# A change to a kernel

A Trainium2 kernel in Tile. Each change is traced through the code before it is run; then its result is given, and at the end why.

## The inputs

The reference program's inputs, by name, type and shape:

~~~text
x: float32 [16, 128, 256]
ctx_2048: float32 [16, 128, 256]
mask_BxS2_if1: int32 [16, 128]
L0_attn_W_to_kv: float32 [64, 256]
L0_attn_W_compress: float32 [32, 64]
L0_attn_ln_gamma: float32 [32]
L0_attn_ln_beta: float32 [32]
L0_attn_W_q_comp: float32 [32, 32]
L0_attn_W_kv_comp: float32 [64, 32]
L0_attn_W_comp2lat: float32 [64, 32]
L0_attn_W_out_res: float32 [256, 64]
L0_attn_b_out_res: float32 [256]
L0_xattn_w_q: float32 [256, 256]
L0_xattn_w_k: float32 [64, 256]
L0_xattn_w_v: float32 [64, 256]
L0_xattn_w_o: float32 [256, 256]
L0_xattn_b_o: float32 [256]
L0_ffn_gate_weight: float32 [32, 256]
L0_ffn_gate_up_proj: float32 [32, 192, 256]
L0_ffn_down_proj: float32 [32, 256, 96]
~~~

## The kernel

This version passes the check below.

~~~python
from contextlib import ExitStack
import numpy as np
import concourse.bass as bass
import concourse.tile as tile
from concourse import mybir
from concourse._compat import with_exitstack
F32 = mybir.dt.float32
I32 = mybir.dt.int32
AF = mybir.ActivationFunctionType
ALU = mybir.AluOpType
AX = mybir.AxisListType
PSUM = bass.MemoryType.PSUM
P = 128
B = 16
D = 256
KC = D // P
NG = 4
GB = B // NG
GT = GB * P
DC = 32
NH, NKV, HG, HD = 32, 8, 4, 8
NE, FF, TOPK = 32, 96, 8
THRESHOLD = 0.8
EPS = 1e-5
BIG = 3.0e38
EXPERT_PARTS = [slice(0, 4), slice(4, 12), slice(12, 22), slice(22, 32)]
C_COS, C_SIN, C_CAUSAL, C_IDENT, C_BM4, C_BM8, C_END = 0, 128, 256, 384, 512, 516, 520
@with_exitstack
def decoder_layer(
    ctx: ExitStack,
    tc: tile.TileContext,
    x: bass.AP,
    ctx_t: bass.AP,
    mask: bass.AP,
    w_kv: bass.AP,
    w_comp_t: bass.AP,
    ln_gb: bass.AP,
    w_qkv_t: bass.AP,
    w_c2l: bass.AP,
    w_res_t: bass.AP,
    b_res: bass.AP,
    xw_q_t: bass.AP,
    xw_k_t: bass.AP,
    xw_v_t: bass.AP,
    xw_o_t: bass.AP,
    xb_o: bass.AP,
    gate_t: bass.AP,
    w_gu_t: bass.AP,
    w_dn_t: bass.AP,
    table: bass.AP,
    out: bass.AP,
):
    nc = tc.nc
    const = ctx.enter_context(tc.tile_pool(name="const", bufs=1))
    small = ctx.enter_context(tc.tile_pool(name="small", bufs=4))
    work = ctx.enter_context(tc.tile_pool(name="work", bufs=2))
    tab = const.tile([P, C_END], F32, tag="tab", name="tab")
    nc.sync.dma_start(out=tab, in_=table)
    ident = tab[:, C_IDENT : C_IDENT + P]
    causal01 = tab[:, C_CAUSAL : C_CAUSAL + P]
    bm4 = tab[:, C_BM4 : C_BM4 + 4]
    bm8 = tab[:, C_BM8 : C_BM8 + 4]
    xres = const.tile([P, B, D], F32, tag="xres", name="xres")
    for g in range(NG):
        nc.sync.dma_start(
            out=xres[:, g * GB : (g + 1) * GB, :],
            in_=x[g * GT : (g + 1) * GT, :].rearrange("(b p) d -> p b d", p=P),
        )
    def load(shape, src, name, eng=nc.scalar):
        t = const.tile(shape, F32, tag=name, name=name)
        eng.dma_start(out=t, in_=src)
        return t
    wkv = load([64, D], w_kv, "wkv")
    wct = load([64, DC], w_comp_t, "wct")
    gb = load([P, 2], ln_gb, "gb")
    wqkv = load([P, 96], w_qkv_t, "wqkv")
    wc2l = load([64, P], w_c2l, "wc2l")
    wrt = load([64, D], w_res_t, "wrt")
    bres = load([P, D], b_res.partition_broadcast(P), "bres")
    xwq = load([P, KC, D], xw_q_t.rearrange("(c p) f -> p c f", p=P), "xwq")
    xwk = load([P, KC, D], xw_k_t.rearrange("(c p) f -> p c f", p=P), "xwk")
    xwv = load([P, KC, 64], xw_v_t.rearrange("(c p) f -> p c f", p=P), "xwv")
    xwo = load([P, KC, D], xw_o_t.rearrange("(c p) f -> p c f", p=P), "xwo")
    xbo = load([P, D], xb_o.partition_broadcast(P), "xbo")
    gate = load([P, KC, NE], gate_t.rearrange("(c p) f -> p c f", p=P), "gate")
    wgu = const.tile([P, KC, NE, 2 * FF], F32, tag="wgu", name="wgu")
    mhalf = const.tile([P, GB], F32, tag="mhalf", name="mhalf")
    nc.vector.memset(mhalf, -0.5)
    cmask = const.tile([P, P], F32, tag="cmask", name="cmask")
    nc.vector.tensor_scalar(cmask, causal01, -1.0e30, None, ALU.mult)
    xmask = const.tile([P, B, P], F32, tag="xmask", name="xmask")
    with tc.tile_pool(name="mload", bufs=1) as mp:
        mi = mp.tile([P, B, P], I32, name="mi")
        nc.scalar.dma_start(out=mi.rearrange("p b s -> p (b s)"), in_=mask.partition_broadcast(P))
        nc.vector.tensor_scalar(xmask, mi, 0, None, ALU.is_equal)
    nc.vector.tensor_tensor(
        xmask, xmask, causal01.unsqueeze(1).to_broadcast([P, B, P]), ALU.max
    )
    some = const.tile([P, B], F32, tag="some", name="some")
    nc.vector.tensor_reduce(some, xmask, AX.X, ALU.min)
    nc.vector.tensor_scalar(some, some, 1.0, None, ALU.is_lt)
    nc.vector.tensor_scalar(xmask, xmask, -BIG, None, ALU.mult)
    xn3t = const.tile([P, KC, B * P], F32, tag="xn3t", name="xn3t")
    comb = const.tile([P, B, NE], F32, tag="comb", name="comb")
    def rstd_of(var, name):
        ve = small.tile([P, GB], F32, tag="ve", name=f"ve_{name}")
        nc.vector.tensor_scalar(ve, var, EPS, None, ALU.add)
        rs = small.tile([P, GB], F32, tag="rs", name=f"rs_{name}")
        nc.gpsimd.tensor_tensor(rs, ve, mhalf, ALU.pow)
        return rs
    def normalise(dst, src, width, name):
        st = small.tile([P, GB, 6], F32, tag="st", name=f"st_{name}")
        mv = small.tile([P, GB, 2], F32, tag="mv", name=f"mv_{name}")
        for j in range(GB):
            nc.vector.bn_stats(st[:, j, :], src[:, j, :])
            nc.vector.bn_aggr(mv[:, j, :], st[:, j, :])
        rs = rstd_of(mv[:, :, 1], name)
        for j in range(GB):
            nc.vector.tensor_scalar(
                dst[:, j, :], src[:, j, :], mv[:, j, 0:1], rs[:, j : j + 1],
                ALU.subtract, ALU.mult,
            )
    def normalised_t(dst, g, ps_pool, name):
        xn = work.tile([P, GB, D], F32, tag="xn", bufs=1, name=f"xn_{name}")
        normalise(xn, xres[:, g * GB : (g + 1) * GB, :], D, name)
        for c in range(KC):
            tp = ps_pool.tile([P, GT], F32, tag="pt", name=f"tp_{name}_{c}")
            for j in range(GB):
                nc.tensor.transpose(
                    tp[:, j * P : (j + 1) * P], xn[:, j, c * P : (c + 1) * P], ident
                )
            if c == 0:
                nc.scalar.copy(dst[:, c, :], tp)
            else:
                nc.vector.tensor_copy(dst[:, c, :], tp)
    with ExitStack() as actx:
        apool = actx.enter_context(tc.tile_pool(name="apool", bufs=1))
        abuf = actx.enter_context(tc.tile_pool(name="abuf", bufs=2))
        pbuf = actx.enter_context(tc.tile_pool(name="pbuf", bufs=3))
        ps = actx.enter_context(tc.tile_pool(name="ps", bufs=2, space=PSUM))
        def softmax_t(s_ps, msk, rsum, name):
            st = pbuf.tile([P, 4, P], F32, tag="sm", name=f"sm_{name}")
            nc.vector.tensor_tensor(st, s_ps, msk.unsqueeze(1).to_broadcast([P, 4, P]), ALU.add)
            nm = small.tile([P, 4], F32, tag="nm", name=f"nm_{name}")
            nc.vector.tensor_reduce(nm, st, AX.X, ALU.max, negate=True)
            pr = pbuf.tile([P, 4, P], F32, tag="pr", name=f"pr_{name}")
            for j in range(4):
                nc.scalar.activation(
                    pr[:, j, :], st[:, j, :], AF.Exp,
                    bias=nm[:, j : j + 1], accum_out=rsum[:, j : j + 1],
                )
            tp = ps.tile([P, 4, P], F32, tag="pt", name=f"ptp_{name}")
            for j in range(4):
                nc.tensor.transpose(tp[:, j, :], pr[:, j, :], ident)
            pt = pbuf.tile([P, 4, P], F32, tag="pt", name=f"pt_{name}")
            nc.vector.tensor_copy(pt, tp)
            return pt
        wcc = apool.tile([P, KC, DC], F32, tag="wcc", name="wcc")
        for c in range(KC):
            wps = ps.tile([P, DC], F32, tag="mm", name=f"wcc_ps{c}")
            nc.tensor.matmul(wps, lhsT=wkv[:, c * P : (c + 1) * P], rhs=wct, start=True, stop=True)
            nc.scalar.copy(wcc[:, c, :], wps)
        wsum = apool.tile([64, D], F32, tag="wsum", name="wsum")
        nc.vector.tensor_tensor(wsum, wkv, wrt, ALU.add)
        wf = apool.tile([P, D], F32, tag="wf", name="wf")
        wf_ps = ps.tile([P, D], F32, tag="mm", name="wf_ps")
        nc.tensor.matmul(wf_ps, lhsT=wc2l, rhs=wsum, start=True, stop=True)
        nc.scalar.copy(wf, wf_ps)
        qs = DC ** -0.5
        wr = apool.tile([P, 5, DC], F32, tag="wr", name="wr")
        H2 = DC // 2
        nc.vector.tensor_scalar(wr[:, 0, :], wqkv[:, 0:DC], qs, None, ALU.mult)
        nc.vector.tensor_scalar(wr[:, 1, 0:H2], wqkv[:, H2:DC], -qs, None, ALU.mult)
        nc.vector.tensor_scalar(wr[:, 1, H2:DC], wqkv[:, 0:H2], qs, None, ALU.mult)
        nc.vector.tensor_copy(wr[:, 2, :], wqkv[:, DC : 2 * DC])
        nc.vector.tensor_scalar(wr[:, 3, 0:H2], wqkv[:, DC + H2 : 2 * DC], -1.0, None, ALU.mult)
        nc.vector.tensor_copy(wr[:, 3, H2:DC], wqkv[:, DC : DC + H2])
        nc.vector.tensor_copy(wr[:, 4, :], wqkv[:, 2 * DC : 3 * DC])
        wbd = apool.tile([P, 5, GB, DC], F32, tag="wbd", name="wbd")
        for i in range(5):
            nc.vector.tensor_tensor(
                wbd[:, i, :, :],
                wr[:, i, :].unsqueeze(1).to_broadcast([P, GB, DC]),
                bm4.unsqueeze(2).to_broadcast([P, GB, DC]),
                ALU.mult,
            )
        def latent_attention(g):
            b0 = g * GB
            xnt = abuf.tile([P, KC, GT], F32, tag="xnt", bufs=1, name=f"xnt_{g}")
            normalised_t(xnt, g, ps, f"a{g}")
            nc.gpsimd.tensor_tensor(
                xres[:, b0 : b0 + GB, :], xres[:, b0 : b0 + GB, :],
                bres.unsqueeze(1).to_broadcast([P, GB, D]), ALU.add,
            )
            c_ps = ps.tile([P, GB, DC], F32, tag="mm", name=f"c_ps_{g}")
            for j in range(GB):
                for c in range(KC):
                    nc.tensor.matmul(
                        c_ps[:, j, :], lhsT=xnt[:, c, j * P : (j + 1) * P], rhs=wcc[:, c, :],
                        start=(c == 0), stop=(c == KC - 1),
                    )
            c_sb = abuf.tile([P, GB, DC], F32, tag="c_sb", name=f"c_sb_{g}")
            nc.scalar.copy(c_sb, c_ps)
            cn = abuf.tile([P, GB, DC], F32, tag="cn", name=f"cn_{g}")
            normalise(cn, c_sb, DC, f"c{g}")
            ct_ps = ps.tile([P, P], F32, tag="mm", name=f"ct_ps_{g}")
            nc.tensor.transpose(ct_ps, cn.rearrange("p j d -> p (j d)"), ident)
            cht = abuf.tile([P, P], F32, tag="cht", name=f"cht_{g}")
            nc.vector.tensor_scalar(cht, ct_ps, gb[:, 0:1], gb[:, 1:2], ALU.mult, ALU.add)
            qk_ps = ps.tile([P, 4, P], F32, tag="s", name=f"qk_ps_{g}")
            for i in range(4):
                nc.tensor.matmul(
                    qk_ps[:, i, :], lhsT=wbd[:, i, :, :].rearrange("p j d -> p (j d)"), rhs=cht,
                    start=True, stop=True,
                )
            v_ps = ps.tile([P, P], F32, tag="mm", name=f"lv_ps_{g}")
            nc.tensor.matmul(
                v_ps, lhsT=cht, rhs=wbd[:, 4, :, :].rearrange("p j d -> p (j d)"),
                start=True, stop=True,
            )
            lv = abuf.tile([P, P], F32, tag="lv", name=f"lv_{g}")
            nc.scalar.copy(lv, v_ps)
            rot = abuf.tile([P, 4, P], F32, tag="rot", name=f"rot_{g}")
            for i in range(4):
                trig = tab[:, C_COS : C_COS + P] if i % 2 == 0 else tab[:, C_SIN : C_SIN + P]
                nc.vector.tensor_tensor(rot[:, i, :], qk_ps[:, i, :], trig, ALU.mult)
            lq = abuf.tile([P, 2, P], F32, tag="lq", name=f"lq_{g}")
            for i in range(2):
                nc.vector.tensor_tensor(
                    lq[:, i, :], rot[:, 2 * i, :], rot[:, 2 * i + 1, :], ALU.add
                )
            kbd = abuf.tile([P, GB, P], F32, tag="kbd", name=f"lkbd_{g}")
            nc.vector.tensor_tensor(
                kbd, lq[:, 1, :].unsqueeze(1).to_broadcast([P, GB, P]),
                bm4.unsqueeze(2).to_broadcast([P, GB, P]), ALU.mult,
            )
            s_ps = ps.tile([P, 4, P], F32, tag="s", name=f"ls_ps_{g}")
            nc.tensor.matmul(
                s_ps.rearrange("p j s -> p (j s)"), lhsT=lq[:, 0, :],
                rhs=kbd.rearrange("p j s -> p (j s)"), start=True, stop=True,
            )
            rsum = small.tile([P, GB], F32, tag="lrsum", name=f"lrsum_{g}")
            pt = softmax_t(s_ps, cmask, rsum, f"l{g}")
            o_ps = ps.tile([P, P], F32, tag="o", name=f"lo_ps_{g}")
            for j in range(GB):
                nc.tensor.matmul(
                    o_ps[j * DC : (j + 1) * DC, :], lhsT=lv[:, j * DC : (j + 1) * DC],
                    rhs=pt[:, j, :], start=True, stop=True,
                )
            rinv = small.tile([P, GB], F32, tag="lrinv", name=f"lrinv_{g}")
            nc.vector.reciprocal(rinv, rsum)
            rx = abuf.tile([P, GB, DC], F32, tag="lrx", name=f"lrx_{g}")
            nc.gpsimd.tensor_copy(rx, rinv.unsqueeze(2).to_broadcast([P, GB, DC]))
            rt_ps = ps.tile([P, P], F32, tag="mm", name=f"lrt_ps_{g}")
            nc.tensor.transpose(rt_ps, rx.rearrange("p j d -> p (j d)"), ident)
            rt = abuf.tile([P, P], F32, tag="lrt", name=f"lrt_{g}")
            nc.scalar.copy(rt, rt_ps)
            on = abuf.tile([P, P], F32, tag="lon", name=f"lon_{g}")
            nc.vector.tensor_tensor(on, o_ps, rt, ALU.mult)
            for j in range(GB):
                y_ps = ps.tile([P, D], F32, tag="mm", name=f"ly_ps_{g}_{j}")
                nc.tensor.matmul(
                    y_ps, lhsT=on[j * DC : (j + 1) * DC, :], rhs=wf[j * DC : (j + 1) * DC, :],
                    start=True, stop=True,
                )
                nc.vector.tensor_tensor(xres[:, b0 + j, :], y_ps, xres[:, b0 + j, :], ALU.add)
        NVB = 2
        vbd = [
            apool.tile([P, NKV, HG, HG * HD], F32, tag=f"vbd{i}", name=f"vbd{i}")
            for i in range(NVB)
        ]
        for t in vbd:
            nc.gpsimd.memset(t, 0.0)
        def cross_attention(g):
            b0 = g * GB
            ct = abuf.tile([P, KC, GT], F32, tag="ct", name=f"ct_{g}")
            nc.sync.dma_start(
                out=ct,
                in_=ctx_t[:, g * GT : (g + 1) * GT].rearrange("(c p) t -> p c t", p=P),
            )
            kt = abuf.tile([P, 2, GT], F32, tag="kt", name=f"kt_{g}")
            for h in range(2):
                k_ps = ps.tile([P, GT], F32, tag="mm", name=f"k_ps_{g}_{h}")
                for c in range(KC):
                    nc.tensor.matmul(
                        k_ps, lhsT=xwk[:, c, h * P : (h + 1) * P], rhs=ct[:, c, :],
                        start=(c == 0), stop=(c == KC - 1),
                    )
                nc.scalar.copy(kt[:, h, :], k_ps)
            xnt = abuf.tile([P, KC, GT], F32, tag="xnt", bufs=1, name=f"xnt2_{g}")
            normalised_t(xnt, g, ps, f"b{g}")
            nc.gpsimd.tensor_tensor(
                xres[:, b0 : b0 + GB, :], xres[:, b0 : b0 + GB, :],
                xbo.unsqueeze(1).to_broadcast([P, GB, D]), ALU.add,
            )
            qt = abuf.tile([P, 2, GT], F32, tag="qt", bufs=1, name=f"qt_{g}")
            for h in range(2):
                q_ps = ps.tile([P, GT], F32, tag="mm", name=f"q_ps_{g}_{h}")
                for c in range(KC):
                    nc.tensor.matmul(
                        q_ps, lhsT=xwq[:, c, h * P : (h + 1) * P], rhs=xnt[:, c, :],
                        start=(c == 0), stop=(c == KC - 1),
                    )
                nc.scalar.mul(qt[:, h, :], q_ps, HD ** -0.5)
            for j in range(GB):
                b = b0 + j
                tok = slice(j * P, (j + 1) * P)
                v_ps = ps.tile([P, NKV, HD], F32, tag="mm", name=f"v_ps_{b}")
                for c in range(KC):
                    nc.tensor.matmul(
                        v_ps.rearrange("p k d -> p (k d)"), lhsT=ct[:, c, tok], rhs=xwv[:, c, :],
                        start=(c == 0), stop=(c == KC - 1),
                    )
                v_sb = abuf.tile([P, NKV, HD], F32, tag="v_sb", name=f"v_sb_{b}")
                nc.scalar.copy(v_sb, v_ps)
                vb = vbd[b % NVB]
                for i in range(HG):
                    nc.gpsimd.tensor_copy(vb[:, :, i, i * HD : (i + 1) * HD], v_sb)
                kbd = abuf.tile([P, 2, HG, P], F32, tag="kbd", name=f"kbd_{b}")
                for h in range(2):
                    nc.gpsimd.tensor_tensor(
                        kbd[:, h, :, :],
                        kt[:, h, tok].unsqueeze(1).to_broadcast([P, HG, P]),
                        bm8.unsqueeze(2).to_broadcast([P, HG, P]), ALU.mult,
                    )
                rsum = small.tile([P, NH], F32, tag="rsum", name=f"rsum_{b}")
                o_ps = ps.tile([P, 2, P], F32, tag="o", name=f"o_ps_{b}")
                for k in range(NKV):
                    h, r = divmod(k, 4)
                    rows = slice(32 * r, 32 * r + 32)
                    s_ps = ps.tile([P, HG, P], F32, tag="s", name=f"s_ps_{b}_{k}")
                    nc.tensor.matmul(
                        s_ps.rearrange("p i s -> p (i s)"), lhsT=qt[rows, h, tok],
                        rhs=kbd[rows, h, :, :].rearrange("p i s -> p (i s)"),
                        start=True, stop=True,
                    )
                    pt = softmax_t(
                        s_ps, xmask[:, b, :], rsum[:, k * HG : (k + 1) * HG], f"x{b}_{k}"
                    )
                    for i in range(HG):
                        nc.tensor.matmul(
                            o_ps[rows, h, :], lhsT=vb[:, k, i, :], rhs=pt[:, i, :],
                            start=(i == 0), stop=(i == HG - 1),
                        )
                rinv = small.tile([P, NH], F32, tag="rinv", name=f"rinv_{b}")
                nc.vector.tensor_scalar(rinv, rsum, some[:, b : b + 1], None, ALU.mult)
                nc.vector.reciprocal(rinv, rinv)
                nc.vector.tensor_scalar(rinv, rinv, some[:, b : b + 1], None, ALU.mult)
                rx = abuf.tile([P, NH, HD], F32, tag="rx", name=f"rx_{b}")
                nc.gpsimd.tensor_copy(rx, rinv.unsqueeze(2).to_broadcast([P, NH, HD]))
                rt_ps = ps.tile([P, 2, P], F32, tag="mm", name=f"rt_ps_{b}")
                for h in range(2):
                    nc.tensor.transpose(
                        rt_ps[:, h, :],
                        rx[:, h * 16 : (h + 1) * 16, :].rearrange("p i d -> p (i d)"), ident,
                    )
                rt = abuf.tile([P, 2, P], F32, tag="rt", name=f"rt_{b}")
                nc.scalar.copy(rt, rt_ps)
                on = abuf.tile([P, 2, P], F32, tag="on", name=f"on_{b}")
                nc.vector.tensor_tensor(on, o_ps, rt, ALU.mult)
                y_ps = ps.tile([P, D], F32, tag="mm", name=f"y_ps_{b}")
                for h in range(2):
                    nc.tensor.matmul(
                        y_ps, lhsT=on[:, h, :], rhs=xwo[:, h, :], start=(h == 0), stop=(h == 1)
                    )
                nc.vector.tensor_tensor(xres[:, b, :], y_ps, xres[:, b, :], ALU.add)
        def route(g):
            b0 = g * GB
            normalised_t(xn3t[:, :, g * GT : (g + 1) * GT], g, ps, f"f{g}")
            l_ps = ps.tile([P, GB, NE], F32, tag="mm", name=f"l_ps_{g}")
            for j in range(GB):
                for c in range(KC):
                    nc.tensor.matmul(
                        l_ps[:, j, :], lhsT=xn3t[:, c, (b0 + j) * P : (b0 + j + 1) * P],
                        rhs=gate[:, c, :], start=(c == 0), stop=(c == KC - 1),
                    )
            lw = small.tile([P, GB, NE + TOPK], F32, tag="lw", name=f"lw_{g}")
            nc.gpsimd.memset(lw, -BIG)
            nc.vector.tensor_copy(lw[:, :, 0:NE], l_ps)
            top = small.tile([P, GB, TOPK], F32, tag="top", name=f"top_{g}")
            for j in range(GB):
                nc.vector.max(top[:, j, :], lw[:, j, 0:NE])
            ex = small.tile([P, GB, NE + TOPK], F32, tag="ex", name=f"ex_{g}")
            nc.vector.tensor_tensor(
                ex[:, :, 0:NE], lw[:, :, 0:NE], top[:, :, 0:1].to_broadcast([P, GB, NE]),
                ALU.subtract,
            )
            nc.vector.tensor_tensor(
                ex[:, :, NE:], top, top[:, :, 0:1].to_broadcast([P, GB, TOPK]), ALU.subtract
            )
            nc.scalar.activation(ex, ex, AF.Exp)
            s8 = small.tile([P, GB], F32, tag="s8", name=f"s8_{g}")
            nc.vector.tensor_reduce(s8, ex[:, :, NE:], AX.X, ALU.add)
            nc.vector.reciprocal(s8, s8)
            cum = small.tile([P, GB, TOPK], F32, tag="cum", name=f"cum_{g}")
            nc.vector.tensor_tensor(
                cum, ex[:, :, NE:], s8.unsqueeze(2).to_broadcast([P, GB, TOPK]), ALU.mult
            )
            for k in range(1, TOPK):
                nc.vector.tensor_tensor(
                    cum[:, :, k : k + 1], cum[:, :, k : k + 1], cum[:, :, k - 1 : k], ALU.add
                )
            act = small.tile([P, GB, TOPK], F32, tag="act", name=f"act_{g}")
            nc.vector.memset(act, 1.0)
            nc.vector.tensor_scalar(
                act[:, :, 1:TOPK], cum[:, :, 0 : TOPK - 1], THRESHOLD, None, ALU.is_lt
            )
            rep = small.tile([P, GB, TOPK], F32, tag="rep", name=f"rep_{g}")
            nc.vector.tensor_tensor(rep, top, act, ALU.mult)
            nc.vector.tensor_scalar(act, act, BIG, -BIG, ALU.mult, ALU.add)
            nc.vector.tensor_tensor(rep, rep, act, ALU.add)
            left = small.tile([P, GB, NE + TOPK], F32, tag="left", name=f"left_{g}")
            for j in range(GB):
                nc.vector.match_replace(left[:, j, :], rep[:, j, :], lw[:, j, :], -3.2e38)
            kept = small.tile([P, GB, NE], F32, tag="kept", name=f"kept_{g}")
            nc.vector.tensor_tensor(kept, left[:, :, 0:NE], lw[:, :, 0:NE], ALU.not_equal)
            nc.vector.tensor_tensor(kept, kept, ex[:, :, 0:NE], ALU.mult)
            sk = small.tile([P, GB], F32, tag="sk", name=f"sk_{g}")
            nc.vector.tensor_reduce(sk, kept, AX.X, ALU.add)
            nc.vector.reciprocal(sk, sk)
            nc.vector.tensor_tensor(
                comb[:, b0 : b0 + GB, :], kept, sk.unsqueeze(2).to_broadcast([P, GB, NE]),
                ALU.mult,
            )
        latent_attention(0)
        for es in EXPERT_PARTS:
            nc.sync.dma_start(
                out=wgu[:, :, es, :], in_=w_gu_t[:, es, :].rearrange("(c p) e f -> p c e f", p=P)
            )
        for g in range(NG):
            cross_attention(g)
            if g + 1 < NG:
                latent_attention(g + 1)
            route(g)
    with tc.tile_pool(name="wdn", bufs=1) as wdp, tc.tile_pool(
        name="hbuf", bufs=3
    ) as hbuf, tc.tile_pool(name="ps_gu", bufs=4, space=PSUM) as ps_gu, tc.tile_pool(
        name="ps_dn", bufs=4, space=PSUM
    ) as ps_dn:
        wdn = wdp.tile([FF, NE, D], F32, tag="wdn", name="wdn")
        for es in EXPERT_PARTS:
            nc.sync.dma_start(out=wdn[:, es, :], in_=w_dn_t[:, es, :])
        def up(g, e):
            halves = []
            for half in range(2):
                t = ps_gu.tile([FF, GT], F32, tag="gu", name=f"gu_{g}_{e}_{half}")
                for c in range(KC):
                    nc.tensor.matmul(
                        t, lhsT=wgu[:, c, e, half * FF : (half + 1) * FF],
                        rhs=xn3t[:, c, g * GT : (g + 1) * GT],
                        start=(c == 0), stop=(c == KC - 1),
                    )
                halves.append(t)
            sg = hbuf.tile([FF, GT], F32, tag="sg", name=f"sg_{g}_{e}")
            nc.scalar.activation(sg, halves[0], AF.Silu)
            ht = hbuf.tile([FF, GT], F32, tag="ht", name=f"ht_{g}_{e}")
            nc.vector.tensor_tensor(ht, halves[1], sg, ALU.mult)
            return ht
        def down(g, e, ht):
            for j in range(GB):
                b = g * GB + j
                d_ps = ps_dn.tile([P, D], F32, tag="dn", name=f"dn_{g}_{e}_{j}")
                nc.tensor.matmul(
                    d_ps, lhsT=ht[:, j * P : (j + 1) * P], rhs=wdn[:, e, :], start=True, stop=True
                )
                nc.vector.scalar_tensor_tensor(
                    xres[:, b, :], d_ps, comb[:, b, e : e + 1], xres[:, b, :],
                    ALU.mult, ALU.add,
                )
        before = None
        for g in range(NG):
            for e in range(NE):
                ht = up(g, e)
                if before is not None:
                    down(*before)
                    if before[1] == NE - 1:
                        store(nc, out, xres, before[0])
                before = (g, e, ht)
        down(*before)
        store(nc, out, xres, NG - 1)
def store(nc, out, xres, g):
    nc.sync.dma_start(
        out=out[g * GT : (g + 1) * GT, :].rearrange("(b p) d -> p b d", p=P),
        in_=xres[:, g * GB : (g + 1) * GB, :],
    )
def constants():
    inv = np.float32(1.0) / np.power(
        np.float32(10000.0), np.arange(0, DC, 2, dtype=np.float32) / np.float32(DC)
    )
    freqs = np.arange(P, dtype=np.float32)[None, :] * inv.astype(np.float32)[:, None]
    freqs = np.tile(np.concatenate([freqs, freqs], axis=0), (GB, 1))
    p = np.arange(P)
    t = np.zeros((P, C_END), np.float32)
    t[:, C_COS : C_COS + P] = np.cos(freqs)
    t[:, C_SIN : C_SIN + P] = np.sin(freqs)
    t[:, C_CAUSAL : C_CAUSAL + P] = p[None, :] > p[:, None]
    t[:, C_IDENT : C_IDENT + P] = np.eye(P)
    t[:, C_BM4 : C_BM4 + 4] = (p // DC)[:, None] == np.arange(4)[None, :]
    t[:, C_BM8 : C_BM8 + 4] = ((p // HD) % HG)[:, None] == np.arange(4)[None, :]
    return t
def kernel(**inputs):
    import concourse.bacc as bacc
    from concourse.bass_utils import run_bass_kernel_spmd as run
    a = {k: np.asarray(v) for k, v in inputs.items()}
    w_k = a["L0_xattn_w_k"].reshape(NKV, 1, HD, D)
    w_k = np.broadcast_to(w_k, (NKV, HG, HD, D)).reshape(D, D)
    arrays = {
        "x": a["x"].reshape(B * P, D),
        "ctx_t": a["ctx_2048"].reshape(B * P, D).T,
        "mask": a["mask_BxS2_if1"].reshape(B * P),
        "w_kv": a["L0_attn_W_to_kv"],
        "w_comp_t": a["L0_attn_W_compress"].T,
        "ln_gb": np.tile(np.stack([a["L0_attn_ln_gamma"], a["L0_attn_ln_beta"]], 1), (GB, 1)),
        "w_qkv_t": np.tile(
            np.concatenate([a["L0_attn_W_q_comp"], a["L0_attn_W_kv_comp"]], 0).T, (GB, 1)
        ),
        "w_c2l": np.tile(a["L0_attn_W_comp2lat"], (1, GB)),
        "w_res_t": a["L0_attn_W_out_res"].T,
        "b_res": a["L0_attn_b_out_res"],
        "xw_q_t": a["L0_xattn_w_q"].T,
        "xw_k_t": w_k.T,
        "xw_v_t": a["L0_xattn_w_v"].T,
        "xw_o_t": a["L0_xattn_w_o"].T,
        "xb_o": a["L0_xattn_b_o"],
        "gate_t": a["L0_ffn_gate_weight"].T,
        "w_gu_t": a["L0_ffn_gate_up_proj"].transpose(2, 0, 1),
        "w_dn_t": a["L0_ffn_down_proj"].transpose(2, 0, 1),
        "table": constants(),
    }
    arrays = {f"in_{k}": np.ascontiguousarray(v) for k, v in arrays.items()}
    nc = bacc.Bacc("TRN2", target_bir_lowering=False, num_devices=1)
    args = [
        nc.dram_tensor(k, v.shape, mybir.dt.from_np(v.dtype), kind="ExternalInput").ap()
        for k, v in arrays.items()
    ]
    args.append(nc.dram_tensor("out", (B * P, D), F32, kind="ExternalOutput").ap())
    with tile.TileContext(nc) as tc:
        decoder_layer(tc, *args)
    r = run(nc, [arrays], core_ids=[0])
    return r.results[0]["out"].reshape(B, P, D)
~~~

## The check

Each version is built for the chip and then run in the instruction-level simulator with its race detector on. The run must end, and the outputs must be finite and agree with the reference within bounds. A version can fail by a data race, a semaphore race, a deadlock, NaN or inf, wrong values, a read of memory that it has not written, or a refusal by the build. The simulator fills memory that was never written with NaN and refuses most reads of bytes that still belong to an earlier tile. Tile gives a tile its slot at its first write; tiles of one tag take their slots in the order in which the code first writes them, while other ready work may be reordered; a deadlock over slots is found when the kernel is built.

## Change 1, to the kernel above

~~~diff
--- before.py
+++ after.py
@@ -10,6 +10,7 @@
 ALU = mybir.AluOpType
 AX = mybir.AxisListType
 PSUM = bass.MemoryType.PSUM
+DRAM = bass.MemoryType.DRAM
 P = 128
 B = 16
 D = 256
@@ -24,7 +25,16 @@
 EPS = 1e-5
 BIG = 3.0e38
 EXPERT_PARTS = [slice(0, 4), slice(4, 12), slice(12, 22), slice(22, 32)]
-C_COS, C_SIN, C_CAUSAL, C_IDENT, C_BM4, C_BM8, C_END = 0, 128, 256, 384, 512, 516, 520
+CAP = B * P
+ROWS = NE * CAP
+RW = 292
+R_TOK, R_SHARE = D, D + 1
+NX = B * P * TOPK // P
+CHUNK = 8
+NACC = 3
+C_COS, C_SIN, C_CAUSAL, C_IDENT, C_BM4, C_BM8 = 0, 128, 256, 384, 512, 516
+C_TRI, C_ONE, C_SEL, C_IOTA, C_EB = 520, 648, 776, 1288, 1416
+C_TRI32, C_JROW, C_CAND, C_P, C_JX, C_J1, C_END = 1448, 1480, 1496, 1500, 1501, 1502, 1503
 @with_exitstack
 def decoder_layer(
     ctx: ExitStack,
@@ -48,6 +58,7 @@
     w_gu_t: bass.AP,
     w_dn_t: bass.AP,
     table: bass.AP,
+    numbers: bass.AP,
     out: bass.AP,
 ):
     nc = tc.nc
@@ -66,8 +77,8 @@
             out=xres[:, g * GB : (g + 1) * GB, :],
             in_=x[g * GT : (g + 1) * GT, :].rearrange("(b p) d -> p b d", p=P),
         )
-    def load(shape, src, name, eng=nc.scalar):
-        t = const.tile(shape, F32, tag=name, name=name)
+    def load(shape, src, name, eng=nc.scalar, dtype=F32):
+        t = const.tile(shape, dtype, tag=name, name=name)
         eng.dma_start(out=t, in_=src)
         return t
     wkv = load([64, D], w_kv, "wkv")
@@ -100,8 +111,17 @@
     nc.vector.tensor_reduce(some, xmask, AX.X, ALU.min)
     nc.vector.tensor_scalar(some, some, 1.0, None, ALU.is_lt)
     nc.vector.tensor_scalar(xmask, xmask, -BIG, None, ALU.mult)
-    xn3t = const.tile([P, KC, B * P], F32, tag="xn3t", name="xn3t")
-    comb = const.tile([P, B, NE], F32, tag="comb", name="comb")
+    num = load([P, B], numbers, "num", dtype=I32)
+    dram = ctx.enter_context(tc.tile_pool(name="dram", bufs=1, space=DRAM))
+    xs = dram.tile([ROWS, RW], F32, tag="xs", name="xs")
+    acc = [dram.tile([B * P, D], F32, tag=f"acc{i}", name=f"acc{i}") for i in range(NACC)]
+    zero = const.tile([P, D], F32, tag="zero", name="zero")
+    nc.vector.memset(zero, 0.0)
+    for a in acc:
+        for b in range(B):
+            nc.sync.dma_start(out=a[b * P : (b + 1) * P, :], in_=zero)
+    before = const.tile([P, NE], F32, tag="before", name="before")
+    nc.vector.memset(before, 0.0)
     def rstd_of(var, name):
         ve = small.tile([P, GB], F32, tag="ve", name=f"ve_{name}")
         nc.vector.tensor_scalar(ve, var, EPS, None, ALU.add)
@@ -120,8 +140,9 @@
                 dst[:, j, :], src[:, j, :], mv[:, j, 0:1], rs[:, j : j + 1],
                 ALU.subtract, ALU.mult,
             )
-    def normalised_t(dst, g, ps_pool, name):
-        xn = work.tile([P, GB, D], F32, tag="xn", bufs=1, name=f"xn_{name}")
+    def normalised_t(dst, g, ps_pool, name, xn=None):
+        if xn is None:
+            xn = work.tile([P, GB, D], F32, tag="xn", bufs=1, name=f"xn_{name}")
         normalise(xn, xres[:, g * GB : (g + 1) * GB, :], D, name)
         for c in range(KC):
             tp = ps_pool.tile([P, GT], F32, tag="pt", name=f"tp_{name}_{c}")
@@ -366,12 +387,18 @@
                 nc.vector.tensor_tensor(xres[:, b, :], y_ps, xres[:, b, :], ALU.add)
         def route(g):
             b0 = g * GB
-            normalised_t(xn3t[:, :, g * GT : (g + 1) * GT], g, ps, f"f{g}")
+            row = work.tile([P, GB, RW], F32, tag="row", name=f"row_{g}")
+            xn3t = abuf.tile([P, KC, GT], F32, tag="xnt", bufs=1, name=f"xn3t_{g}")
+            normalised_t(xn3t, g, ps, f"f{g}", xn=row[:, :, 0:D])
+            nc.vector.memset(row[:, :, R_SHARE + NE :], 0.0)
+            nc.vector.tensor_copy(
+                row[:, :, R_TOK].bitcast(I32), num[:, b0 : b0 + GB]
+            )
             l_ps = ps.tile([P, GB, NE], F32, tag="mm", name=f"l_ps_{g}")
             for j in range(GB):
                 for c in range(KC):
                     nc.tensor.matmul(
-                        l_ps[:, j, :], lhsT=xn3t[:, c, (b0 + j) * P : (b0 + j + 1) * P],
+                        l_ps[:, j, :], lhsT=xn3t[:, c, j * P : (j + 1) * P],
                         rhs=gate[:, c, :], start=(c == 0), stop=(c == KC - 1),
                     )
             lw = small.tile([P, GB, NE + TOPK], F32, tag="lw", name=f"lw_{g}")
@@ -414,14 +441,48 @@
                 nc.vector.match_replace(left[:, j, :], rep[:, j, :], lw[:, j, :], -3.2e38)
             kept = small.tile([P, GB, NE], F32, tag="kept", name=f"kept_{g}")
             nc.vector.tensor_tensor(kept, left[:, :, 0:NE], lw[:, :, 0:NE], ALU.not_equal)
+            base = small.tile([P, GB, NE], F32, tag="base", name=f"base_{g}")
+            for j in range(GB):
+                nc.vector.tensor_copy(base[:, j, :], before)
+                nc.vector.tensor_tensor(before, before, kept[:, j, :], ALU.add)
+            r_ps = ps.tile([P, GB, NE], F32, tag="mm", name=f"r_ps_{g}")
+            r_all = r_ps.rearrange("p j e -> p (j e)")
+            nc.tensor.matmul(
+                r_all, lhsT=tab[:, C_TRI : C_TRI + P], rhs=kept.rearrange("p j e -> p (j e)"),
+                start=True, stop=False,
+            )
+            nc.tensor.matmul(
+                r_all, lhsT=tab[:, C_ONE : C_ONE + P], rhs=base.rearrange("p j e -> p (j e)"),
+                start=False, stop=True,
+            )
+            dst = small.tile([P, GB, NE], F32, tag="dst", name=f"dst_{g}")
+            nc.vector.tensor_tensor(
+                dst, tab[:, C_EB : C_EB + NE].unsqueeze(1).to_broadcast([P, GB, NE]), r_ps,
+                ALU.subtract,
+            )
+            nc.vector.tensor_tensor(dst, dst, kept, ALU.mult)
+            d8 = small.tile([P, GB, TOPK], F32, tag="d8", name=f"d8_{g}")
+            for j in range(GB):
+                nc.vector.max(d8[:, j, :], dst[:, j, :])
+            di = small.tile([P, GB, TOPK], I32, tag="di", name=f"di_{g}")
+            nc.vector.tensor_scalar(di, d8, -1.0, float(ROWS), ALU.mult, ALU.add)
             nc.vector.tensor_tensor(kept, kept, ex[:, :, 0:NE], ALU.mult)
             sk = small.tile([P, GB], F32, tag="sk", name=f"sk_{g}")
             nc.vector.tensor_reduce(sk, kept, AX.X, ALU.add)
             nc.vector.reciprocal(sk, sk)
             nc.vector.tensor_tensor(
-                comb[:, b0 : b0 + GB, :], kept, sk.unsqueeze(2).to_broadcast([P, GB, NE]),
-                ALU.mult,
-            )
+                row[:, :, R_SHARE : R_SHARE + NE], kept,
+                sk.unsqueeze(2).to_broadcast([P, GB, NE]), ALU.mult,
+            )
+            for j in range(GB):
+                for k in range(TOPK):
+                    sent = nc.gpsimd.indirect_dma_start(
+                        out=xs, out_offset=bass.IndirectOffsetOnAxis(ap=di[:, j, k : k + 1], axis=0),
+                        in_=row[:, j, :], in_offset=None,
+                        bounds_check=ROWS - 1, oob_is_err=False,
+                    )
+                    tc.declare_no_dep(sent.ins, group="sent", reason="rows are distinct")
+                    tc.add_to_no_dep_group("sent", sent.ins)
         latent_attention(0)
         for es in EXPERT_PARTS:
             nc.sync.dma_start(
@@ -432,52 +493,144 @@
             if g + 1 < NG:
                 latent_attention(g + 1)
             route(g)
-    with tc.tile_pool(name="wdn", bufs=1) as wdp, tc.tile_pool(
-        name="hbuf", bufs=3
-    ) as hbuf, tc.tile_pool(name="ps_gu", bufs=4, space=PSUM) as ps_gu, tc.tile_pool(
-        name="ps_dn", bufs=4, space=PSUM
-    ) as ps_dn:
-        wdn = wdp.tile([FF, NE, D], F32, tag="wdn", name="wdn")
-        for es in EXPERT_PARTS:
-            nc.sync.dma_start(out=wdn[:, es, :], in_=w_dn_t[:, es, :])
-        def up(g, e):
-            halves = []
-            for half in range(2):
-                t = ps_gu.tile([FF, GT], F32, tag="gu", name=f"gu_{g}_{e}_{half}")
-                for c in range(KC):
-                    nc.tensor.matmul(
-                        t, lhsT=wgu[:, c, e, half * FF : (half + 1) * FF],
-                        rhs=xn3t[:, c, g * GT : (g + 1) * GT],
-                        start=(c == 0), stop=(c == KC - 1),
-                    )
-                halves.append(t)
-            sg = hbuf.tile([FF, GT], F32, tag="sg", name=f"sg_{g}_{e}")
-            nc.scalar.activation(sg, halves[0], AF.Silu)
-            ht = hbuf.tile([FF, GT], F32, tag="ht", name=f"ht_{g}_{e}")
-            nc.vector.tensor_tensor(ht, halves[1], sg, ALU.mult)
-            return ht
-        def down(g, e, ht):
-            for j in range(GB):
-                b = g * GB + j
-                d_ps = ps_dn.tile([P, D], F32, tag="dn", name=f"dn_{g}_{e}_{j}")
-                nc.tensor.matmul(
-                    d_ps, lhsT=ht[:, j * P : (j + 1) * P], rhs=wdn[:, e, :], start=True, stop=True
-                )
-                nc.vector.scalar_tensor_tensor(
-                    xres[:, b, :], d_ps, comb[:, b, e : e + 1], xres[:, b, :],
-                    ALU.mult, ALU.add,
-                )
-        before = None
-        for g in range(NG):
-            for e in range(NE):
-                ht = up(g, e)
-                if before is not None:
-                    down(*before)
-                    if before[1] == NE - 1:
-                        store(nc, out, xres, before[0])
-                before = (g, e, ht)
-        down(*before)
-        store(nc, out, xres, NG - 1)
+    wdp = ctx.enter_context(tc.tile_pool(name="wdn", bufs=1))
+    hbuf = ctx.enter_context(tc.tile_pool(name="hbuf", bufs=4))
+    pp = ctx.enter_context(tc.tile_pool(name="pp", bufs=2, space=PSUM))
+    wdn = wdp.tile([FF, NE * D], F32, tag="wdn", name="wdn")
+    for es in EXPERT_PARTS:
+        nc.sync.dma_start(
+            out=wdn[:, es.start * D : es.stop * D].rearrange("p (e d) -> p e d", d=D),
+            in_=w_dn_t[:, es, :],
+        )
+    ones = tab[:, C_ONE : C_ONE + P]
+    pcol = tab[:, C_P : C_P + 1]
+    valid = wdp.tile([P, NE + NX], I32, tag="valid", name="valid")
+    n_ps = pp.tile([P, NE], F32, tag="x", name="n_ps")
+    nc.tensor.matmul(n_ps, lhsT=ones, rhs=before, start=True, stop=True)
+    nc.vector.tensor_scalar(valid[:, 0:NE], n_ps, pcol, None, ALU.is_gt)
+    c_ps = pp.tile([NE, 1], F32, tag="g", name="c_ps")
+    nc.tensor.matmul(c_ps, lhsT=before, rhs=ones[:, 0:1], start=True, stop=True)
+    np2 = wdp.tile([NE, 2], F32, tag="np2", name="np2")
+    nc.vector.tensor_copy(np2[:, 0:1], c_ps)
+    more = wdp.tile([NE, 16], F32, tag="more", name="more")
+    nc.vector.tensor_scalar(
+        more[:, 1:16], tab[0:NE, C_JROW + 1 : C_JROW + 16], np2[:, 0:1], None, ALU.is_lt
+    )
+    xt = wdp.tile([NE, 1], F32, tag="xt", name="xt")
+    nc.vector.tensor_reduce(xt, more[:, 1:16], AX.X, ALU.add)
+    t_ps = pp.tile([NE, 2], F32, tag="h", name="t_ps")
+    nc.tensor.matmul(
+        t_ps[:, 0:1], lhsT=tab[0:NE, C_TRI32 : C_TRI32 + NE], rhs=xt, start=True, stop=True
+    )
+    nc.tensor.matmul(t_ps[:, 1:2], lhsT=tab[0:NE, C_ONE : C_ONE + NE], rhs=xt, start=True, stop=True)
+    nc.vector.tensor_copy(np2[:, 1:2], t_ps[:, 0:1])
+    total = wdp.tile([NE, 1], I32, tag="total", name="total")
+    nc.vector.tensor_copy(total, t_ps[:, 1:2])
+    q_ps = pp.tile([P, 4, 2], F32, tag="y", name="q_ps")
+    for q in range(4):
+        nc.tensor.matmul(
+            q_ps[:, q, :], lhsT=tab[0:NE, C_SEL + q * P : C_SEL + (q + 1) * P], rhs=np2,
+            start=True, stop=True,
+        )
+    nq = wdp.tile([P, 4, 2], F32, tag="nq", name="nq")
+    nc.vector.tensor_copy(nq, q_ps)
+    pos = wdp.tile([P, 4], F32, tag="pos", name="pos")
+    nc.vector.tensor_scalar(
+        pos, nq[:, :, 0], tab[:, C_JX : C_JX + 1], 9999.0, ALU.is_le, ALU.mult
+    )
+    nc.vector.tensor_tensor(pos, pos, nq[:, :, 1], ALU.add)
+    nc.vector.tensor_scalar(pos, pos, tab[:, C_J1 : C_J1 + 1], None, ALU.add)
+    rem = wdp.tile([P, 4], F32, tag="rem", name="rem")
+    nc.vector.tensor_scalar(rem, nq[:, :, 0], tab[:, C_JX : C_JX + 1], None, ALU.subtract)
+    hot = wdp.tile([P, 4, NX], F32, tag="hot", name="hot")
+    for q in range(4):
+        nc.vector.tensor_scalar(
+            hot[:, q, :], tab[:, C_IOTA : C_IOTA + NX], pos[:, q : q + 1], None, ALU.is_equal
+        )
+    rb = wdp.tile([P, 4, P], F32, tag="rb", name="rb")
+    nc.vector.tensor_copy(rb, rem.unsqueeze(2).to_broadcast([P, 4, P]))
+    v_ps = pp.tile([P, NX], F32, tag="x", name="v_ps")
+    for q in range(4):
+        nc.tensor.matmul(v_ps, lhsT=rb[:, q, :], rhs=hot[:, q, :], start=(q == 0), stop=(q == 3))
+    nc.vector.tensor_scalar(valid[:, NE:], v_ps, pcol, None, ALU.is_gt)
+    w_ps = pp.tile([1, NX], F32, tag="g", name="w_ps")
+    for q in range(4):
+        nc.tensor.matmul(
+            w_ps, lhsT=tab[:, C_CAND + q : C_CAND + q + 1], rhs=hot[:, q, :],
+            start=(q == 0), stop=(q == 3),
+        )
+    lrow = wdp.tile([1, NX], I32, tag="lrow", name="lrow")
+    nc.vector.tensor_scalar(lrow, w_ps, float(P), None, ALU.mult)
+    lexp = wdp.tile([1, NX], I32, tag="lexp", name="lexp")
+    nc.vector.tensor_scalar(lexp, lrow, 11, None, ALU.logical_shift_right)
+    slot = wdp.tile([P, NE + NX], I32, tag="slot", name="slot")
+    nc.gpsimd.memset(slot, B * P)
+    wgu_flat = wgu.rearrange("p c e f -> p (c e f)")
+    def expert_tile(i, row0, e_pe, e_dve):
+        xt_ = hbuf.tile([P, RW], F32, tag="xt", bufs=6, name=f"xt_{i}")
+        nc.sync.dma_start(out=xt_, in_=xs[bass.ds(row0, P), :])
+        x_ps = pp.tile([P, KC, P], F32, tag="x", name=f"x_ps_{i}")
+        for c in range(KC):
+            nc.tensor.transpose(x_ps[:, c, :], xt_[:, c * P : (c + 1) * P], ident)
+        xT = hbuf.tile([P, KC, P], F32, tag="xT", name=f"xT_{i}")
+        nc.scalar.copy(xT, x_ps)
+        g_ps = pp.tile([P, 2 * FF], F32, tag="g", name=f"g_ps_{i}")
+        for c in range(KC):
+            nc.tensor.matmul(
+                g_ps, lhsT=xT[:, c, :],
+                rhs=wgu_flat[:, bass.ds(e_pe * (2 * FF) + c * NE * 2 * FF, 2 * FF)],
+                start=(c == 0), stop=(c == KC - 1),
+            )
+        sg = hbuf.tile([P, FF], F32, tag="sg", name=f"sg_{i}")
+        nc.scalar.activation(sg, g_ps[:, 0:FF], AF.Silu)
+        h = hbuf.tile([P, FF], F32, tag="h", name=f"h_{i}")
+        nc.vector.tensor_tensor(h, g_ps[:, FF:], sg, ALU.mult)
+        h_ps = pp.tile([FF, P], F32, tag="h", name=f"h_ps_{i}")
+        nc.tensor.transpose(h_ps, h, ident)
+        hT = hbuf.tile([FF, P], F32, tag="hT", name=f"hT_{i}")
+        nc.vector.tensor_copy(hT, h_ps)
+        y_ps = pp.tile([P, D], F32, tag="y", name=f"y_ps_{i}")
+        nc.tensor.matmul(
+            y_ps, lhsT=hT, rhs=wdn[:, bass.ds(e_pe * D, D)], start=True, stop=True
+        )
+        y = hbuf.tile([P, D], F32, tag="yo", name=f"y_{i}")
+        nc.vector.tensor_scalar(
+            y, y_ps, xt_[:, bass.ds(e_dve + R_SHARE, 1)], None, ALU.mult
+        )
+        nc.vector.copy_predicated(
+            slot[:, i : i + 1], valid[:, i : i + 1], xt_[:, R_TOK : R_TOK + 1].bitcast(I32)
+        )
+        nc.gpsimd.indirect_dma_start(
+            out=acc[i % NACC],
+            out_offset=bass.IndirectOffsetOnAxis(ap=slot[:, i : i + 1], axis=0),
+            in_=y, in_offset=None, bounds_check=B * P - 1, oob_is_err=False,
+            compute_op=ALU.add,
+        )
+    for e in range(NE):
+        expert_tile(e, e * CAP, e, e)
+    n_more = nc.values_load(total[0:1, 0:1], min_val=0, max_val=NX)
+    def chunk(c):
+        if c == NX // CHUNK:
+            return
+        with tc.If(n_more > c * CHUNK):
+            for i in range(c * CHUNK, (c + 1) * CHUNK):
+                row0 = nc.sync.value_load(lrow[0:1, i : i + 1], min_val=0, max_val=ROWS - P)
+                e_pe = nc.tensor.value_load(lexp[0:1, i : i + 1], min_val=0, max_val=NE - 1)
+                e_dve = nc.vector.value_load(lexp[0:1, i : i + 1], min_val=0, max_val=NE - 1)
+                expert_tile(NE + i, row0, e_pe, e_dve)
+            chunk(c + 1)
+    chunk(0)
+    for g in range(NG):
+        part = hbuf.tile([P, NACC, GB, D], F32, tag="part", bufs=2, name=f"part_{g}")
+        for k in range(NACC):
+            nc.sync.dma_start(
+                out=part[:, k, :, :],
+                in_=acc[k][g * GT : (g + 1) * GT, :].rearrange("(b p) d -> p b d", p=P),
+            )
+        xg = xres[:, g * GB : (g + 1) * GB, :]
+        for k in range(NACC):
+            nc.vector.tensor_tensor(xg, xg, part[:, k, :, :], ALU.add)
+        store(nc, out, xres, g)
 def store(nc, out, xres, g):
     nc.sync.dma_start(
         out=out[g * GT : (g + 1) * GT, :].rearrange("(b p) d -> p b d", p=P),
@@ -497,6 +650,19 @@
     t[:, C_IDENT : C_IDENT + P] = np.eye(P)
     t[:, C_BM4 : C_BM4 + 4] = (p // DC)[:, None] == np.arange(4)[None, :]
     t[:, C_BM8 : C_BM8 + 4] = ((p // HD) % HG)[:, None] == np.arange(4)[None, :]
+    e, q, j = np.arange(NE), np.arange(4), np.arange(16)
+    t[:, C_TRI : C_TRI + P] = p[:, None] < p[None, :]
+    t[:, C_ONE : C_ONE + P] = 1.0
+    for k in q:
+        t[:NE, C_SEL + k * P : C_SEL + (k + 1) * P] = e[:, None] == (8 * k + p // 16)[None, :]
+    t[:, C_IOTA : C_IOTA + P] = p[None, :]
+    t[:, C_EB : C_EB + NE] = (ROWS - e * CAP)[None, :]
+    t[:NE, C_TRI32 : C_TRI32 + NE] = e[:, None] < e[None, :]
+    t[:, C_JROW : C_JROW + 16] = (P * j)[None, :]
+    t[:, C_CAND : C_CAND + 4] = (P * q)[None, :] + p[:, None]
+    t[:, C_P] = p
+    t[:, C_JX] = np.where(p % 16 == 0, 1.0e6, P * (p % 16))
+    t[:, C_J1] = p % 16 - 1
     return t
 def kernel(**inputs):
     import concourse.bacc as bacc
@@ -526,6 +692,7 @@
         "w_gu_t": a["L0_ffn_gate_up_proj"].transpose(2, 0, 1),
         "w_dn_t": a["L0_ffn_down_proj"].transpose(2, 0, 1),
         "table": constants(),
+        "numbers": (np.arange(B)[None, :] * P + np.arange(P)[:, None]).astype(np.int32),
     }
     arrays = {f"in_{k}": np.ascontiguousarray(v) for k, v in arrays.items()}
     nc = bacc.Bacc("TRN2", target_bir_lowering=False, num_devices=1)
~~~

### Trace

1. The diff, in order. Constants: `CAP` = 2048, `ROWS` = 65536, `RW` = 292, `NX` = 128, and a table of 1503 columns. `load` gains a dtype. `xn3t` and `comb` go; `num`, DRAM tiles `xs` [65536, 292] and `acc0..2` [2048, 256], `zero` and `before` arrive. `normalised_t` may take `xn`. `route` fills `row`, ranks tokens per expert (`base`, `r_ps`, `dst`, `d8`, `di`) and scatters rows to `xs`. The dense expert phase is replaced by index building on PSUM tags x, g, h, y, by `expert_tile`, by nested `If` chunks and by a final sum over `acc`. `constants` and `arrays` gain the matching data.

2. SBUF space in the first phase, in bytes per partition, with slots rounded to 32. `const`: `tab` 6016, `xres` 16384, `wgu` 49152, `xmask` 8192, the three [2, 256] cross weights 6144, `zero` 1024, the rest 6720; total 93632. `small`: 4832 × 4 = 19328. `work`: `row` 4672 × 2 plus `xn` 4096 = 13440. `apool` 13696, `abuf` 52736, `pbuf` 18432. The sum is 211264 against about 208 KiB, or 212992. The earlier sum was 210080, so the growth is 1184 and about 1,600 bytes remain.

3. Space in the second phase. `apool`, `abuf` and `pbuf` close with `actx`; `wdn` takes 32768, `part` 12288 × 2, and the other tiles a few tens of KiB. PSUM uses four tags with two buffers each, all of at most one bank: eight banks. It fits.

4. Rank arithmetic. For token p of block j, `r_ps` is the strict-triangle sum of `kept` plus the ones-matrix sum of `base`, and `base` copies `before` ahead of the add. `dst` is 65536 − 2048e − rank where kept, at least 65536 − 63488 − 2047 = 1, and 0 elsewhere. `max` sorts eight of them, and `di` = 65536 − value. Is an unused choice written somewhere? It becomes 65536, above `bounds_check=ROWS - 1`, and is dropped by `oob_is_err=False`. All values are exact in fp32.

5. Do the 32 scatters of one `route` lose an order against the later loads of `xs`? The exemption is declared for members of group "sent"; the `dma_start` from `xs` is not added to it, so its dependency is not removed by the printed lines. Rows differ by (expert, rank), hence the scatters do not overlap.

6. Contents of `row`. Columns 0:256 come from `normalise`, 256 from `num` through an int32 view, 257:289 from the shares, and 289:292 from `memset(row[:, :, R_SHARE + NE :], 0.0)`. All 292 columns are written before the send. PSUM operands: `dst` takes one from SBUF and one from `r_ps`; no GpSimd instruction touches PSUM.

7. Work list. With n = 300 for expert 0, `more` counts 128 and 256 below 300, giving two extra tiles. `pos` is T + j − 1 for j = 1 and 2; `rem` is 172 and 44; `lrow` is 128 × 1 and 128 × 2. A candidate with j = 3 has 300 ≤ 384, so 9999 moves it outside `C_IOTA`. For expert 31, candidate 497 gives row 63616 and `63616 >> 11` = 31. At most 2048 × 8 / 128 = 128 extras exist, equal to `NX`.

8. Two groups in one bank: `t_ps[:, 0:1]` and `t_ps[:, 1:2]` each start with `start=True`. The Trainium skill's PSUM page states that a first matmul clears bits over the bank and not data; each group here is one matmul, so both columns survive. In `q_ps` the same holds for four single matmuls.

9. Accumulation into `acc`. Tile i adds to `acc[i % NACC]`; i and i + 3 name the same tile, an ordinary tracked write pair, and `zero` is stored through the same tiles earlier. The DMA page of the Trainium skill warns that duplicates in one accumulating DMA lose additions; one tile holds one expert, so each valid token appears once, and invalid lanes carry 2048, which exceeds `bounds_check=B * P - 1`. Destination indices are sound.

10. What does a tile load beyond its valid rows? `nc.sync.dma_start(out=xt_, in_=xs[bass.ds(row0, P), :])` always moves 128 rows. Writers of `xs`: only the indirect sends. No line clears `xs`, while `acc` and `slot` are both initialised. For n = 300, the tile at row 256 has rows 256 to 299 written and 300 to 383 never written. An expert with n < 128 meets this in its static tile already; otherwise its last extra tile does. Only counts that are all multiples of 128 (a zero count would leave the whole static tile unwritten) avoid it, which 32 data-dependent counts will not give.

11. Does `valid` close that? It is used in `copy_predicated(slot[:, i : i + 1], valid[:, i : i + 1], ...)`, after the load, and guards only the scatter index. The DMA has read the unwritten rows; `nc.tensor.transpose(x_ps[:, c, :], xt_[...], ident)` then reads them, followed by the matmul with `wgu_flat`, Silu, the second transpose and the share multiply. The rows hold NaN under the check. If transposes only move data, the NaN stays in its own token lanes and the scatter drops them, so the final output could stay finite; the reads of unwritten memory happen nevertheless. If the transpose sums products with zeros, the NaN spreads to valid lanes too.

12. Remaining places. Padding entries of the last chunk load row 0 with `v_ps` = 0, so no lane is valid; their `xs` rows 0 to 127 are written if expert 0 has 128 tokens. `chunk` nests 16 deep and stops at 16; each register load names its own engine. The final `part` loads follow the `acc` tiles, and `xres` is added three times before `store`. No slot cycle is visible: `xt` has six buffers and its last reader is in the same tile.

13. Weighing. The index arithmetic, banks and accumulations hold, and the space sum fits narrowly. The fault met on essentially every run is the load of `xs` rows that no send wrote. It is first a read of never-written memory; NaN further along is its consequence. The remaining chance lies in the check tolerating those rows, since the scatter discards them. The forecast is a failure by an unwritten read.

Verdict before the run: it reads memory that it has not written, or goes out of bounds (chance of passing: 36 in 100).

### Result

The version produced NaN or inf.

~~~text
NonfiniteError: xs_119 has 37084 nan elements, 99.21875%
~~~

## Trying a fix

Step 10 found this fault. The load of `xt_` takes 128 × 292 = 37376 elements of `xs`; 37084 is 127 × 292, so 127 of its 128 rows (99.21875%) were never written. The repair tried here gives every row of `xs` a finite value before the sends.

~~~diff
--- before.py
+++ after.py
@@ -116,9 +116,14 @@
     xs = dram.tile([ROWS, RW], F32, tag="xs", name="xs")
     acc = [dram.tile([B * P, D], F32, tag=f"acc{i}", name=f"acc{i}") for i in range(NACC)]
-    zero = const.tile([P, D], F32, tag="zero", name="zero")
+    zero = const.tile([P, RW], F32, tag="zero", name="zero")
     nc.vector.memset(zero, 0.0)
     for a in acc:
         for b in range(B):
-            nc.sync.dma_start(out=a[b * P : (b + 1) * P, :], in_=zero)
+            nc.sync.dma_start(out=a[b * P : (b + 1) * P, :], in_=zero[:, 0:D])
+    for e in range(NE):
+        nc.sync.dma_start(
+            out=xs[e * CAP : (e + 1) * CAP, :].rearrange("(n p) d -> p n d", p=P),
+            in_=zero.unsqueeze(1).to_broadcast([P, CAP // P, RW]),
+        )
     before = const.tile([P, NE], F32, tag="before", name="before")
     nc.vector.memset(before, 0.0)
~~~

Thirty-two stores of 2048 rows cover all 65536 rows, and each send stays ordered after them because they are outside group "sent". Padding rows then give zero products and their indices are dropped. `zero` grows from 1024 to 1184 bytes, within the about 1,600 left. The risks are the repeated source in a DMA, and a lost order between some send and a load, which the NaN could have hidden. Neither outweighs the closed fault. Chance of passing: 75 in 100.

The patched version passed the check.

The run confirms that the fault is gone and that no second fault showed behind it; the patched version was not run on a chip. The patch cures the fault: each row that a tile can load now has a writer ordered before the sends. It gives up leaving most of `xs` untouched: all 65536 rows are stored once, and the sends wait for those stores. The wider `zero` and the stores to `xs` stand in one hunk and were tested only together.

## Why change 1 failed

The rule comes from the stated check: memory that was never written is NaN, and the 128-row load reads it whatever `valid` later drops. Before the change, `xn3t` and `comb` were written for every token and each expert took all of them, so no padding rows existed.

The effect on a chip is unclear: stale lanes are dropped by the scatter, but the first transpose combines all 128 rows against `ident`, and whether a stale NaN or inf would reach valid lanes stays open.

The trace in hindsight. Steps 10 and 11 decided it: the fixed load, the sends as sole writers, and `valid` coming too late. Step 13 and the verdict miss the form of the report: they forecast a failure by an unwritten read, but the check reported NaN, found in `xs` itself rather than at a later result. The result settles the doubt in step 13 that the check might tolerate rows the scatter discards: it does not. Step 11's question whether NaN spreads through the transpose stays open.

To carry over. When a dense pass becomes gathered tiles of fixed size, check that every row a tile loads has a writer, the padding rows included; a mask applied to the scatter index later does not cover the load.
